# A change to a kernel

A Trainium2 kernel in Tile. Each change is traced through the code before it is run; then its result is given, and at the end why.

## The inputs

The reference program's inputs, by name, type and shape:

~~~text
L0_attn_x: float32 [1, 2048, 256]
L0_attn_W_qkv: float32 [256, 768]
L0_attn_W_o: float32 [256, 256]
L0_ffn_w_gate_up: float32 [2048, 256]
L0_ffn_w_proj: float32 [256, 1024]
L1_attn_Wq: float32 [256, 256]
L1_attn_bq: float32 [256]
L1_attn_Wk: float32 [256, 256]
L1_attn_bk: float32 [256]
L1_attn_Wv: float32 [256, 256]
L1_attn_bv: float32 [256]
L1_attn_Wo: float32 [256, 256]
L1_attn_bo: float32 [256]
L1_ffn_w_gate: float32 [256, 1024]
L1_ffn_w_up: float32 [256, 1024]
L1_ffn_w_down: float32 [1024, 256]
~~~

## The kernel

This version passes the check below. Lines that stand in the diff are not repeated here, as marked.

~~~python
from contextlib import ExitStack
import numpy as np
import concourse.bass as bass
import concourse.tile as tile
from concourse import mybir
from concourse._compat import with_exitstack
from concourse.masks import make_identity
F32 = mybir.dt.float32
BF16 = mybir.dt.bfloat16
AF = mybir.ActivationFunctionType
ALU = mybir.AluOpType
AX = mybir.AxisListType
PSUM = bass.MemoryType.PSUM
P = 128
S = 2048
E = 256
DC = E // P
H = 16
D = E // H
SLOT = 32
G = 4
F = 1024
FC = F // P
CH = 512
NCH = S // CH
T = CH // P
MASK = -1.0e30
RB = D
RM = D + 1
@with_exitstack
def macaron_kernel(ctx: ExitStack, tc: tile.TileContext, a, out):
    nc = tc.nc
    cpool = ctx.enter_context(tc.tile_pool(name="const", bufs=1))
# ... lines 34 to 48 stand in the diff
        nc.sync.dma_start(
            out=x, in_=a["xT"][:, c * CH : (c + 1) * CH].rearrange("(dc p) s -> p dc s", p=P)
        )
# ... lines 52 to 70 stand in the diff
    ones_m = cpool.tile([P, P], F32, name="ones_m")
    nc.vector.memset(ones_m, 1.0)
    half_m = cpool.tile([P, P], BF16, name="half_m")
    nc.vector.memset(half_m, 0.0)
    nc.vector.memset(half_m[0:64, 0:64], 1.0)
    nc.vector.memset(half_m[64:128, 64:128], 1.0)
    eps_ln = cpool.tile([P, 1], F32, name="eps_ln")
    nc.vector.memset(eps_ln, 1e-5)
    eps_rms = cpool.tile([P, 1], F32, name="eps_rms")
    nc.vector.memset(eps_rms, float(np.finfo(np.float32).eps))
    den_m = cpool.tile([P, P], F32, name="den_m")
    nc.sync.dma_start(out=den_m, in_=a["den_m"])
    slope4 = cpool.tile([P, H], F32, name="slope4")
    nc.sync.dma_start(out=slope4, in_=a["slope4"])
    base4 = cpool.tile([P, NCH, H], F32, name="base4")
    nc.sync.dma_start(out=base4, in_=a["base4"])
    alibi = cpool.tile([P, H, T * NCH], F32, name="alibi")
    nc.sync.dma_start(out=alibi, in_=a["alibi"])
    jcol = cpool.tile([P, S // P], F32, name="jcol")
    nc.sync.dma_start(out=jcol, in_=a["jcol"])
    cos_t = cpool.tile([P, S // P, D], F32, name="cos_t")
# ... lines 92 to 99 stand in the diff
        aw = qp.tile([P, 512], BF16, tag="aw", name=f"aw{i}")
# ... lines 101 to 107 stand in the diff
        big = qp.tile([P, 512], BF16, tag="big", name=f"big{i}")
        nc.vector.scalar_tensor_tensor(big, sc, 257.0 / 512.0, aw, ALU.mult, ALU.is_lt)
        q = qp.tile([P, 512], BF16, tag="q", name=f"q{i}")
        nc.vector.tensor_tensor(q, big, sg, ALU.mult)
        wh = qp.tile([P, 512], BF16, tag="wh", name=f"wh{i}")
        nc.vector.tensor_tensor(wh, q, sc, ALU.mult)
        df = qp.tile([P, 512], BF16, tag="df", name=f"df{i}")
        nc.vector.tensor_tensor(df, wh, wb, ALU.subtract)
        wq = qp.tile([P, 512], BF16, tag="wq", name=f"wq{i}")
        nc.vector.tensor_tensor(wq, wb, df, ALU.add)
        nc.scalar.copy(dst, wq)
    with tc.tile_pool(name="quant_raw", bufs=4) as rp, tc.tile_pool(name="quant", bufs=2) as qp:
        i = 0
        for n in range(2 * F // 512):
            for dc in range(DC):
                raw = rp.tile([P, 512], F32, tag="raw", name=f"rawg{dc}{n}")
                nc.sync.dma_start(
                    out=raw, in_=a["w_gu0"][dc * P : (dc + 1) * P, n * 512 : (n + 1) * 512]
                )
                quantize(raw, wgu0[:, dc, n * 512 : (n + 1) * 512], qp, i)
                i += 1
        for n in range(FC // 2):
            raw = rp.tile([P, 2, E], F32, tag="raw", name=f"rawp{n}")
            nc.sync.dma_start(
                out=raw,
                in_=a["w_p0"][n * 2 * P : (n + 1) * 2 * P, :].rearrange("(fc p) d -> p fc d", p=P),
            )
            quantize(
                raw.rearrange("p f d -> p (f d)"),
                wp0[:, 2 * n : 2 * n + 2, :].rearrange("p f d -> p (f d)"),
                qp,
                i,
            )
            i += 1
    def load_attn(layer):
        wqkv = wpool.tile([P, DC, 3 * E], F32, tag="wqkv", name=f"wqkv{layer}")
        nc.scalar.dma_start(
            out=wqkv, in_=a[f"w_qkv{layer}"].rearrange("(dc p) f -> p dc f", p=P)
        )
        wo = wpool.tile([P, G, E], F32, tag="wo", name=f"wo{layer}")
# ... lines 148 to 164 stand in the diff
        nc.vector.tensor_tensor(
            xc, x, pm.unsqueeze(1).to_broadcast([P, DC, CH]), ALU.subtract
# ... lines 167 to 184 stand in the diff
                    pg[:, half, :],
                    lhsT=wgu[:, dc, half * F + f * P : half * F + (f + 1) * P],
                    rhs=xn[:, dc, :],
                    start=dc == 0,
# ... lines 189 to 210 stand in the diff
            nc.scalar.activation(sl, pg[:, 0, :], AF.Silu)
            nc.vector.tensor_tensor(h[:, f, :], sl, pg[:, 1, :], ALU.mult)
            sq = hp.tile([P, CH], F32, tag="sq", bufs=3, name=f"sq_{name}_{f}")
            nc.gpsimd.tensor_tensor(sq, h[:, f, :], h[:, f, :], ALU.mult)
            nc.tensor.matmul(pss, lhsT=ones_m, rhs=sq, start=f == 0, stop=f == FC - 1)
# ... lines 216 to 226 stand in the diff
            hr = hp.tile([P, 4, CH], F32, tag="hr", bufs=2, name=f"hr_{name}_{q}")
            for r in range(4):
                pg = gate_up(xn, wgu1, 4 * q + r, f"{name}_{q}{r}")
                sl = hp.tile([P, CH], F32, tag="sl", bufs=3, name=f"sl_{name}_{q}{r}")
                nc.scalar.activation(sl, pg[:, 0, :], AF.Silu)
                nc.vector.tensor_tensor(hr[:, r, :], sl, pg[:, 1, :], ALU.mult)
            ab = hp.tile([P, 4, CH], F32, tag="ab", bufs=2, name=f"ab_{name}_{q}")
            nc.scalar.activation(ab, hr, AF.Abs)
            ge = hp.tile([P, 6, CH], BF16, tag="ge", bufs=2, name=f"ge_{name}_{q}")
            at = 0
            for m in range(3):
                n = 3 - m
                nc.vector.tensor_tensor(
                    ge[:, at : at + n, :],
                    ab[:, m : m + 1, :].to_broadcast([P, n, CH]),
                    ab[:, m + 1 : 4, :],
                    ALU.is_ge,
                )
                at += n
            ct = hp.tile([P, 4, CH], BF16, tag="ct", bufs=2, name=f"ct_{name}_{q}")
            nc.vector.tensor_tensor(ct[:, 0, :], ge[:, 0, :], ge[:, 1, :], ALU.add)
            nc.vector.tensor_tensor(ct[:, 0, :], ct[:, 0, :], ge[:, 2, :], ALU.add)
            nc.vector.tensor_tensor(ct[:, 1, :], ge[:, 0, :], ge[:, 3, :], ALU.subtract)
            nc.vector.tensor_tensor(ct[:, 1, :], ct[:, 1, :], ge[:, 4, :], ALU.subtract)
            nc.vector.tensor_tensor(ct[:, 2:4, :], ge[:, 1:3, :], ge[:, 3:5, :], ALU.add)
            nc.vector.tensor_tensor(ct[:, 2, :], ct[:, 2, :], ge[:, 5, :], ALU.subtract)
            nc.vector.tensor_tensor(ct[:, 3, :], ct[:, 3, :], ge[:, 5, :], ALU.add)
            for r, (bound, op) in enumerate(
                ((2.0, ALU.is_ge), (-1.0, ALU.is_le), (0.0, ALU.is_le), (1.0, ALU.is_le))
            ):
# ... lines 257 to 309 stand in the diff
                                stop=layer == 0 and dc == DC - 1,
# ... lines 311 to 344 stand in the diff
                                qk[:, :, 1 - o :: 2],
# ... lines 346 to 514 stand in the diff
        ) as hp:
            for c in range(NCH):
                one(c, lp, hp, f"{name}_{c}")
# ... lines 518 to 524 stand in the diff
    for c in range(NCH):
        nc.sync.dma_start(
            out=out[:, c * CH : (c + 1) * CH].rearrange("(dc p) s -> p dc s", p=P), in_=xs[c]
        )
def _constants():
    f32 = np.float32
    slopes = (2.0 ** (-8.0 / np.arange(1, H + 1))).astype(f32)
    den = np.zeros((P, P), f32)
    for r in range(P):
        den[r // SLOT * SLOT + D, r] = 1.0
    base = (np.arange(NCH) * CH + CH // 2).astype(f32)
    p = np.arange(P)[:, None, None]
    off = np.arange(T * NCH)[None, None, :]
    rel = (p + P * (off - (NCH - 1) * T) - CH // 2).astype(f32)
    theta = np.power(10000.0, -(np.arange(0, D, 2) / D)).astype(f32).repeat(2)
    angles = np.arange(S, dtype=f32)[:, None] * theta[None, :]
    sign = np.tile(np.array([-1.0, 1.0], f32), D // 2)
    def by_tile(v):
        return np.ascontiguousarray(v.reshape(S // P, P, D).transpose(1, 0, 2))
    return {
        "den_m": den,
        "slope4": np.tile(4 * slopes, (P, 1)),
        "base4": np.tile((4 * slopes)[None, :] * base[:, None], (P, 1, 1)),
        "alibi": np.ascontiguousarray(slopes[None, :, None] * rel),
        "jcol": np.ascontiguousarray(np.arange(S, dtype=f32).reshape(S // P, P).T),
        "cos": by_tile(np.cos(angles)),
        "sin": by_tile(np.sin(angles) * sign),
    }
def _slots(w):
    out = np.zeros((H, SLOT, w.shape[1]), w.dtype)
    out[:, :D] = w.reshape(H, D, -1)
    return out.reshape(H * SLOT, -1)
def kernel(**inputs):
    import concourse.bacc as _bacc
    import concourse.tile as _tile
    from concourse import mybir as _mybir
    from concourse.bass_utils import run_bass_kernel_spmd as _run
    v = {k: np.asarray(x) for k, x in inputs.items()}
    def grouped(w):
        return w.reshape(FC // 4, P, 4, -1).transpose(0, 2, 1, 3).reshape(F, -1)
    arrays = {
        "xT": v["L0_attn_x"][0].T,
        "w_gu0": v["L0_ffn_w_gate_up"].T,
        "w_p0": v["L0_ffn_w_proj"].T,
        "w_qkv0": v["L0_attn_W_qkv"],
        "w_o0": _slots(v["L0_attn_W_o"]),
        "w_gu1": np.concatenate(
            [grouped(v["L1_ffn_w_gate"].T).T, grouped(v["L1_ffn_w_up"].T).T], axis=1
        ),
        "w_d1": grouped(v["L1_ffn_w_down"]),
        "w_qkv1": np.concatenate(
            [v["L1_attn_Wq"].T, v["L1_attn_Wk"].T, v["L1_attn_Wv"].T], axis=1
        ),
        "b_qkv1": np.concatenate([v["L1_attn_bq"], v["L1_attn_bk"], v["L1_attn_bv"]])[None, :],
        "w_o1": _slots(v["L1_attn_Wo"].T),
        "b_o1": v["L1_attn_bo"].reshape(DC, P).T,
    }
    arrays.update(_constants())
    arrays = {f"in_{k}": np.ascontiguousarray(x) for k, x in arrays.items()}
    nc = _bacc.Bacc("TRN2", target_bir_lowering=False, num_devices=1)
    args = {
        k[3:]: nc.dram_tensor(k, x.shape, _mybir.dt.from_np(x.dtype), kind="ExternalInput").ap()
        for k, x in arrays.items()
    }
    out = nc.dram_tensor("out_dram", (E, S), F32, kind="ExternalOutput").ap()
    with _tile.TileContext(nc) as tc:
        macaron_kernel(tc, args, out)
    r = _run(nc, [arrays], core_ids=[0])
    return np.ascontiguousarray(r.results[0]["out_dram"].T)[None]
~~~

## The check

Each version is built for the chip and then run in the instruction-level simulator with its race detector on. The run must end, and the outputs must be finite and agree with the reference within bounds. A version can fail by a data race, a semaphore race, a deadlock, NaN or inf, wrong values, a read of memory that it has not written, or a refusal by the build. The simulator fills memory that was never written with NaN and refuses most reads of bytes that still belong to an earlier tile. Tile gives a tile its slot at its first write; tiles of one tag take their slots in the order in which the code first writes them, while other ready work may be reordered; a deadlock over slots is found when the kernel is built. The race detector takes semaphore waits and drains, with what follows from them, as order. Queue order serves between TensorE's matmuls and transposes, except in the row-tile case below; on another engine it does not order a compute instruction's write after an earlier compute instruction's read, whatever the distance. It also counts as data races, when nothing orders them, two engines on one PSUM bank and 32-partition quadrant, reads included; two matmuls from different row tiles of one tiling mode into one bank and quadrant; and two Pool instructions in which different Q7 cores both read or both write the same 16 partitions, the cores being counted from each operand's start partition. A wait on an engine's compute instruction covers its earlier compute instructions. Most reads of SBUF or PSUM bytes last written under another tensor's name are refused, padding included.

## Change 1, to the kernel above

~~~diff
--- before.py
+++ after.py
@@ -34,15 +34,14 @@
     wpool = ctx.enter_context(tc.tile_pool(name="weights", bufs=1))
     xpool = ctx.enter_context(tc.tile_pool(name="x", bufs=1))
     ps2 = ctx.enter_context(tc.tile_pool(name="ps2", bufs=2, space=PSUM))
+    ps3 = ctx.enter_context(tc.tile_pool(name="ps3", bufs=3, space=PSUM))
     ps1 = ctx.enter_context(tc.tile_pool(name="ps1", bufs=1, space=PSUM))
-    def ps_a(name):
-        return ps2.tile([P, 2, CH], F32, tag="a", name=name)
-    def ps_b(name):
-        return ps1.tile([P, 2, CH], F32, tag="b", name=name)
-    def ps_c(name):
-        return ps1.tile([P, CH], F32, tag="c", name=name)
-    def ps_d(name):
-        return ps1.tile([P, CH], F32, tag="d", name=name)
+    def ps_pair(name):
+        return ps2.tile([P, 2, CH], F32, tag="pair", name=name)
+    def ps_one(name):
+        return ps3.tile([P, CH], F32, tag="one", name=name)
+    def ps_acc(name):
+        return ps1.tile([P, CH], F32, tag="acc", name=name)
     xs = []
     for c in range(NCH):
         x = xpool.tile([P, DC, CH], F32, tag=f"x{c}", name=f"x{c}")
@@ -52,19 +51,11 @@
         xs.append(x)
     ident = cpool.tile([P, P], F32, name="ident")
     make_identity(nc, ident)
-    identb = cpool.tile([P, P], BF16, name="identb")
-    nc.vector.tensor_copy(identb, ident)
-    mask_qk = cpool.tile([P, P], BF16, name="mask_qk")
-    nc.gpsimd.memset(mask_qk, 0.0)
+    mask_w = cpool.tile([P, CH], F32, name="mask_w")
+    nc.gpsimd.memset(mask_w, 0.0)
     nc.gpsimd.affine_select(
-        out=mask_qk, in_=mask_qk, compare_op=ALU.is_ge, fill=MASK, base=0,
-        pattern=[[-1, P]], channel_multiplier=1,
-    )
-    mask_kq = cpool.tile([P, P], BF16, name="mask_kq")
-    nc.gpsimd.memset(mask_kq, 0.0)
-    nc.gpsimd.affine_select(
-        out=mask_kq, in_=mask_kq, compare_op=ALU.is_ge, fill=MASK, base=0,
-        pattern=[[1, P]], channel_multiplier=-1,
+        out=mask_w[:, CH - P : CH], in_=mask_w[:, CH - P : CH], compare_op=ALU.is_ge, fill=MASK,
+        base=0, pattern=[[-1, P]], channel_multiplier=1,
     )
     mean_m = cpool.tile([P, P], F32, name="mean_m")
     nc.vector.memset(mean_m, 1.0 / E)
@@ -92,8 +83,10 @@
     nc.sync.dma_start(out=cos_t, in_=a["cos"])
     sin_t = cpool.tile([P, S // P, D], F32, name="sin_t")
     nc.sync.dma_start(out=sin_t, in_=a["sin"])
-    wgu0 = wpool.tile([P, DC, 2 * F], F32, name="wgu0")
-    wp0 = wpool.tile([P, FC, E], F32, name="wp0")
+    ffn0_scope = ExitStack()
+    w0pool = ffn0_scope.enter_context(tc.tile_pool(name="weights0", bufs=1, side="right"))
+    wgu0 = w0pool.tile([P, DC, 2 * F], F32, name="wgu0")
+    wp0 = w0pool.tile([P, FC, E], F32, name="wp0")
     def quantize(raw, dst, qp, i):
         wb = qp.tile([P, 512], BF16, tag="wb", name=f"wb{i}")
         nc.vector.tensor_copy(wb, raw)
@@ -101,7 +94,7 @@
         nc.scalar.activation(aw, wb, AF.Abs)
         sg = qp.tile([P, 512], BF16, tag="sg", name=f"sg{i}")
         nc.scalar.activation(sg, wb, AF.Sign)
-        ps = ps_a(f"psq{i}")[:, 0, :]
+        ps = ps_one(f"psq{i}")
         nc.tensor.matmul(ps, lhsT=half_m, rhs=aw, start=True, stop=True)
         sc = qp.tile([P, 512], BF16, tag="sc", name=f"sc{i}")
         nc.vector.tensor_scalar(sc, ps, 1.0 / 64.0, 1e-8, ALU.mult, ALU.max)
@@ -148,17 +141,13 @@
         nc.scalar.dma_start(out=wo, in_=a[f"w_o{layer}"].rearrange("(g p) d -> p g d", p=P))
         return wqkv, wo
     attn_w = {0: load_attn(0)}
-    wgu1 = wpool.tile([P, DC, 2 * F], F32, name="wgu1")
-    nc.gpsimd.dma_start(out=wgu1, in_=a["w_gu1"].rearrange("(dc p) f -> p dc f", p=P))
-    wd1 = wpool.tile([P, FC, E], F32, name="wd1")
-    nc.gpsimd.dma_start(out=wd1, in_=a["w_d1"].rearrange("(fc p) d -> p fc d", p=P))
     b_qkv = wpool.tile([1, 3 * E], F32, name="b_qkv")
     nc.gpsimd.dma_start(out=b_qkv, in_=a["b_qkv1"])
     b_o = wpool.tile([P, DC], F32, name="b_o")
     nc.gpsimd.dma_start(out=b_o, in_=a["b_o1"])
-    def layernorm(c, lp, name, bufs=2):
+    def layernorm_pieces(c, lp, name, bufs=1):
         x = xs[c]
-        pm = ps_d(f"pm_{name}")
+        pm = ps_one(f"pm_{name}")
         for dc in range(DC):
             nc.tensor.matmul(pm, lhsT=mean_m, rhs=x[:, dc, :], start=dc == 0, stop=dc == DC - 1)
         xc = lp.tile([P, DC, CH], F32, tag="xc", bufs=bufs, name=f"xc_{name}")
@@ -167,18 +156,27 @@
         )
         xn = lp.tile([P, DC, CH], F32, tag="xn", bufs=bufs, name=f"xn_{name}")
         nc.scalar.activation(xn, xc, AF.Square)
-        pv = ps_d(f"pv_{name}")
+        yield
+        pv = ps_one(f"pv_{name}")
         for dc in range(DC):
             nc.tensor.matmul(pv, lhsT=mean_m, rhs=xn[:, dc, :], start=dc == 0, stop=dc == DC - 1)
-        sd = lp.tile([P, CH], F32, tag="rd", bufs=bufs, name=f"sd_{name}")
+        sd = lp.tile([P, CH], F32, tag="sd", bufs=bufs, name=f"sd_{name}")
         nc.scalar.activation(sd, pv, AF.Sqrt, bias=eps_ln)
         nc.vector.reciprocal(sd, sd)
         nc.vector.tensor_tensor(
             xn, xc, sd.unsqueeze(1).to_broadcast([P, DC, CH]), ALU.mult
         )
+        yield
         return xn
+    def layernorm(c, lp, name):
+        pieces = layernorm_pieces(c, lp, name, bufs=2)
+        while True:
+            try:
+                next(pieces)
+            except StopIteration as end:
+                return end.value
     def gate_up(xn, wgu, f, name):
-        pg = ps_a(f"pg_{name}")
+        pg = ps_pair(f"pg_{name}")
         for half in range(2):
             for dc in range(DC):
                 nc.tensor.matmul(
@@ -189,22 +187,21 @@
                     stop=dc == DC - 1,
                 )
         return pg
-    def down(h, w, name):
-        po = ps_b(f"po_{name}")
-        for dc in range(DC):
-            for f in range(FC):
-                nc.tensor.matmul(
-                    po[:, dc, :],
-                    lhsT=w[:, f, dc * P : (dc + 1) * P],
-                    rhs=h[:, f, :],
-                    start=f == 0,
-                    stop=f == FC - 1,
-                )
+    def down(h, w, dc, name):
+        po = ps_one(f"po_{name}_{dc}")
+        for f in range(FC):
+            nc.tensor.matmul(
+                po,
+                lhsT=w[:, f, dc * P : (dc + 1) * P],
+                rhs=h[:, f, :],
+                start=f == 0,
+                stop=f == FC - 1,
+            )
         return po
     def ffn0(c, lp, hp, name):
         xn = layernorm(c, lp, name)
         h = hp.tile([P, FC, CH], F32, tag="h", name=f"h_{name}")
-        pss = ps_c(f"pss_{name}")
+        pss = ps_acc(f"pss_{name}")
         for f in range(FC):
             pg = gate_up(xn, wgu0, f, f"{name}_{f}")
             sl = hp.tile([P, CH], F32, tag="sl", bufs=3, name=f"sl_{name}_{f}")
@@ -216,11 +213,15 @@
         inv = hp.tile([P, CH], F32, tag="inv", bufs=2, name=f"inv_{name}")
         nc.scalar.activation(inv, pss, AF.Sqrt, bias=eps_rms, scale=1.0 / F)
         nc.vector.reciprocal(inv, inv)
-        po = down(h, wp0, name)
-        y = hp.tile([P, DC, CH], F32, tag="y", bufs=1, name=f"y_{name}")
-        nc.vector.tensor_tensor(y, po, inv.unsqueeze(1).to_broadcast([P, DC, CH]), ALU.mult)
-        nc.vector.scalar_tensor_tensor(xs[c], y, 0.5, xs[c], ALU.mult, ALU.add)
+        for dc in range(DC):
+            po = down(h, wp0, dc, name)
+            y = hp.tile([P, CH], F32, tag="y", bufs=2, name=f"y_{name}_{dc}")
+            nc.vector.tensor_tensor(y, po, inv, ALU.mult)
+            nc.vector.scalar_tensor_tensor(
+                xs[c][:, dc, :], y, 0.5, xs[c][:, dc, :], ALU.mult, ALU.add
+            )
     def ffn1(c, lp, hp, name):
+        wgu1, wd1 = w1
         xn = layernorm(c, lp, name)
         h = hp.tile([P, FC, CH], F32, tag="h", name=f"h_{name}")
         for q in range(FC // 4):
@@ -257,53 +258,61 @@
                 nc.vector.scalar_tensor_tensor(
                     h[:, 4 * q + r, :], ct[:, r, :], bound, hr[:, r, :], op, ALU.mult
                 )
-        po = down(h, wd1, name)
-        nc.vector.scalar_tensor_tensor(xs[c], po, 0.5, xs[c], ALU.mult, ALU.add)
+        for dc in range(DC):
+            po = down(h, wd1, dc, name)
+            nc.vector.scalar_tensor_tensor(
+                xs[c][:, dc, :], po, 0.5, xs[c][:, dc, :], ALU.mult, ALU.add
+            )
     def attention(layer):
         wqkv, wo = attn_w[layer]
+        VW = D + 1
+        engines = {
+            mybir.EngineType.PE,
+            mybir.EngineType.Activation,
+            mybir.EngineType.DVE,
+            mybir.EngineType.Pool,
+        }
         with ExitStack() as st:
             kv = st.enter_context(tc.tile_pool(name=f"kv{layer}", bufs=1))
             ap = st.enter_context(tc.tile_pool(name=f"at{layer}", bufs=2))
+            st.enter_context(tc.manual_schedule(engines=engines))
             kT = [
                 kv.tile([P, G, CH], F32, tag=f"kT{c}", name=f"kT{layer}_{c}") for c in range(NCH)
             ]
             va = [
-                kv.tile([P, T, H, SLOT], F32, tag=f"va{c}", name=f"va{layer}_{c}")
+                kv.tile([P, T, H * VW + SLOT - VW], F32, tag=f"va{c}", name=f"va{layer}_{c}")
                 for c in range(NCH)
             ]
             qtok = [
-                kv.tile([P, T, 4, SLOT], F32, tag=f"qt{g}", name=f"qt{layer}_{g}")
-                for g in range(G)
+                kv.tile([P, T, H, SLOT], F32, tag=f"qt{i}", name=f"qt{layer}_{i}") for i in range(2)
             ]
             ktok = [kv.tile([P, H, SLOT], F32, tag=f"kt{i}", name=f"kt{layer}_{i}") for i in range(2)]
             for c in range(NCH):
                 nc.gpsimd.memset(va[c], 1.0)
-            for g in range(G):
-                nc.gpsimd.memset(qtok[g], 0.0)
             for i in range(2):
+                nc.gpsimd.memset(qtok[i], 0.0)
                 nc.gpsimd.memset(ktok[i], 0.0)
                 nc.gpsimd.memset(ktok[i][:, :, RM : RM + 1], 1.0)
-            def project(c):
-                xn = layernorm(c, ap, f"a{layer}_{c}", bufs=1)
-                qT = [
-                    ap.tile([P, CH], F32, tag=f"qT{g}", bufs=1, name=f"qT{layer}_{c}_{g}")
-                    for g in range(G)
-                ]
-                for g in range(G):
-                    nc.gpsimd.memset(qtok[g][:, :, :, RM : RM + 1], 0.0)
-                    if layer == 0:
-                        nc.gpsimd.tensor_copy(
-                            qtok[g][:, :, :, RB],
-                            slope4[:, 4 * g : 4 * g + 4].unsqueeze(1).to_broadcast([P, T, 4]),
-                        )
+            qTs = {}
+            qMs = {}
+            yTs = {}
+            def prep(c):
+                xn = yield from layernorm_pieces(c, ap, f"a{layer}_{c}")
+                qt = qtok[c % 2]
+                qT = ap.tile([P, G, CH], F32, tag="qT", bufs=2, name=f"qT{layer}_{c}")
+                qTs[c] = qT
+                nc.gpsimd.memset(qt[:, :, :, RM : RM + 1], 0.0)
+                if layer == 0:
+                    for t in range(T):
+                        nc.gpsimd.tensor_copy(qt[:, t, :, RB], slope4)
                 for t in range(T):
                     tt = c * T + t
                     kt = ktok[tt % 2]
-                    pp = ps_a(f"pp{layer}_{tt}")
-                    for j, (lo, hi) in enumerate(((0, 2 * E), (2 * E, 3 * E))):
+                    def project(lo, hi):
+                        pp = ps_one(f"pp{layer}_{tt}_{lo}")[:, 0 : hi - lo]
                         for dc in range(DC):
                             nc.tensor.matmul(
-                                pp[:, j, 0 : hi - lo],
+                                pp,
                                 lhsT=xn[:, dc, t * P : (t + 1) * P],
                                 rhs=wqkv[:, dc, lo:hi],
                                 start=dc == 0,
@@ -311,34 +320,29 @@
                             )
                         if layer == 1:
                             nc.tensor.matmul(
-                                pp[:, j, 0 : hi - lo],
+                                pp,
                                 lhsT=ones_m[0:1, :],
                                 rhs=b_qkv[:, lo:hi],
                                 start=False,
                                 stop=True,
                             )
-                    nc.scalar.copy(
-                        va[c][:, t, :, 0:D], pp[:, 1, 0:E].rearrange("p (h d) -> p h d", d=D)
-                    )
-                    qk = pp[:, 0, :].rearrange("p (h d) -> p h d", d=D)
+                        return pp
+                    qk = project(0, 2 * E).rearrange("p (h d) -> p h d", d=D)
                     if layer == 0:
                         nc.gpsimd.tensor_copy(
                             kt[:, :, RB], jcol[:, tt : tt + 1].to_broadcast([P, H])
                         )
-                        for g in range(G):
-                            nc.vector.tensor_copy(
-                                qtok[g][:, t, :, 0:D], qk[:, 4 * g : 4 * g + 4, :]
-                            )
+                        nc.scalar.copy(qt[:, t, :, 0:D], qk[:, 0:H, :])
                         nc.scalar.copy(kt[:, :, 0:D], qk[:, H : 2 * H, :])
                     else:
-                        direct = ap.tile([P, 2 * H, D], F32, tag="y", name=f"rc{tt}")
+                        direct = ap.tile([P, 2 * H, D], F32, tag="rc", bufs=1, name=f"rc{tt}")
                         nc.vector.tensor_tensor(
                             direct,
                             qk,
                             cos_t[:, tt, :].unsqueeze(1).to_broadcast([P, 2 * H, D]),
                             ALU.mult,
                         )
-                        turned = ap.tile([P, 2 * H, D], F32, tag="rd", bufs=1, name=f"rs{tt}")
+                        turned = ap.tile([P, 2 * H, D], F32, tag="rs", bufs=1, name=f"rs{tt}")
                         for o in range(2):
                             nc.vector.tensor_tensor(
                                 turned[:, :, o::2],
@@ -346,169 +350,276 @@
                                 sin_t[:, tt, o::2].unsqueeze(1).to_broadcast([P, 2 * H, D // 2]),
                                 ALU.mult,
                             )
-                        for g in range(G):
-                            hs = slice(4 * g, 4 * g + 4)
-                            nc.gpsimd.tensor_tensor(
-                                qtok[g][:, t, :, 0:D], direct[:, hs, :], turned[:, hs, :], ALU.add
-                            )
                         nc.gpsimd.tensor_tensor(
                             kt[:, :, 0:D], direct[:, H:, :], turned[:, H:, :], ALU.add
                         )
-                    pt = ps_b(f"pt{layer}_{tt}").rearrange("p a (g s) -> p a g s", g=G)
+                        nc.gpsimd.tensor_tensor(
+                            qt[:, t, :, 0:D], direct[:, 0:H, :], turned[:, 0:H, :], ALU.add
+                        )
+                    yield
+                    pv = project(2 * E, 3 * E)
+                    nc.scalar.copy(
+                        va[c][:, t, 0 : H * VW].rearrange("p (h d) -> p h d", d=VW)[:, :, 0:D],
+                        pv.rearrange("p (h d) -> p h d", d=D),
+                    )
+                    yield
+                    pt = ps_one(f"ptk{layer}_{tt}").rearrange("p (g s) -> p g s", g=G)
                     for g in range(G):
                         nc.tensor.transpose(
-                            pt[:, 0, g, :],
+                            pt[:, g, :],
                             kt[:, 4 * g : 4 * g + 4, :].rearrange("p h s -> p (h s)"),
                             ident,
                         )
+                    nc.scalar.copy(kT[c][:, :, t * P : (t + 1) * P], pt)
+                    yield
+                    pt = ps_one(f"ptq{layer}_{tt}").rearrange("p (g s) -> p g s", g=G)
                     for g in range(G):
                         nc.tensor.transpose(
-                            pt[:, 1, g, :], qtok[g][:, t].rearrange("p h s -> p (h s)"), ident
-                        )
-                    nc.scalar.copy(kT[c][:, :, t * P : (t + 1) * P], pt[:, 0])
-                    for g in range(G):
-                        nc.vector.tensor_copy(qT[g][:, t * P : (t + 1) * P], pt[:, 1, g, :])
-                return qT
-            def maxima(c, g, qT):
-                mx = ap.tile([P, T, 4, NCH], F32, tag="mx", name=f"mx{layer}_{c}_{g}")
-                for t in range(T):
-                    for kc in range(c + 1):
-                        w = (t + 1) * P if kc == c else CH
-                        for hp in range(2):
-                            pq = ps_b(f"pq{layer}_{c}_{g}_{t}_{kc}_{hp}")
-                            for i in range(2):
-                                r0 = (2 * hp + i) * SLOT
-                                nc.tensor.matmul(
-                                    pq[:, i, 0:w],
-                                    lhsT=qT[g][r0 : r0 + SLOT, t * P : (t + 1) * P],
-                                    rhs=kT[kc][r0 : r0 + SLOT, g, 0:w],
-                                    start=True,
-                                    stop=kc < c,
-                                )
-                            if kc == c:
-                                for i in range(2):
-                                    nc.tensor.matmul(
-                                        pq[:, i, w - P : w],
-                                        lhsT=identb,
-                                        rhs=mask_qk,
-                                        start=False,
-                                        stop=True,
-                                    )
-                            nc.vector.tensor_reduce(
-                                mx[:, t, 2 * hp : 2 * hp + 2, kc : kc + 1],
-                                pq[:, :, 0:w],
-                                AX.X,
-                                ALU.max,
-                            )
-                neg = ap.tile([P, T, 4], F32, tag="neg", name=f"neg{layer}_{c}_{g}")
-                nc.vector.tensor_reduce(neg, mx[:, :, :, 0 : c + 1], AX.X, ALU.max, negate=True)
+                            pt[:, g, :],
+                            qt[:, t, 4 * g : 4 * g + 4, :].rearrange("p h s -> p (h s)"),
+                            ident,
+                        )
+                    nc.scalar.copy(qT[:, :, t * P : (t + 1) * P], pt)
+                    yield
+            mxs = {}
+            def mx_unit(n, t, kc, slots):
+                c, g = divmod(n, G)
+                if n not in mxs:
+                    mxs[n] = ap.tile([P, T, 4, NCH], F32, tag="mx", name=f"mx{layer}_{n}")
+                mx = mxs[n]
+                w = (t + 1) * P if kc == c else CH
+                for hh in slots:
+                    r0 = hh * SLOT
+                    pq = ps_one(f"pq{layer}_{n}_{t}_{kc}_{hh}")[:, 0:w]
+                    nc.tensor.matmul(
+                        pq,
+                        lhsT=qTs[c][r0 : r0 + SLOT, g, t * P : (t + 1) * P],
+                        rhs=kT[kc][r0 : r0 + SLOT, g, 0:w],
+                        start=True,
+                        stop=True,
+                    )
+                    to = mx[:, t, hh, kc : kc + 1]
+                    if kc < c:
+                        nc.vector.tensor_reduce(to, pq, AX.X, ALU.max)
+                    else:
+                        junk = ap.tile(
+                            [P, CH], BF16, tag="junk", bufs=1, name=f"jk{layer}_{n}_{t}_{hh}"
+                        )
+                        nc.vector.tensor_tensor_reduce(
+                            out=junk[:, 0:w],
+                            in0=pq,
+                            in1=mask_w[:, CH - w : CH],
+                            scale=1.0,
+                            scalar=MASK,
+                            op0=ALU.add,
+                            op1=ALU.max,
+                            accum_out=to,
+                        )
+            def mx_end(n):
+                c, g = divmod(n, G)
+                hs = slice(4 * g, 4 * g + 4)
+                qt = qtok[c % 2]
+                neg = ap.tile([P, T, 4], F32, tag="neg", name=f"neg{layer}_{n}")
+                nc.vector.tensor_reduce(
+                    neg, mxs.pop(n)[:, :, :, 0 : c + 1], AX.X, ALU.max, negate=True
+                )
                 if layer == 0:
                     nc.gpsimd.tensor_tensor(
-                        qtok[g][:, :, :, RM],
+                        qt[:, :, hs, RM],
                         neg,
-                        base4[:, c, 4 * g : 4 * g + 4].unsqueeze(1).to_broadcast([P, T, 4]),
+                        base4[:, c, hs].unsqueeze(1).to_broadcast([P, T, 4]),
                         ALU.add,
                     )
-                    nc.gpsimd.memset(qtok[g][:, :, :, RB : RB + 1], 0.0)
+                    nc.gpsimd.memset(qt[:, :, hs, RB : RB + 1], 0.0)
                 else:
-                    nc.gpsimd.tensor_copy(qtok[g][:, :, :, RM], neg)
-                pt = ps_d(f"ptm{layer}_{c}_{g}")
+                    nc.gpsimd.tensor_copy(qt[:, :, hs, RM], neg)
+            def mx_turn(n):
+                c, g = divmod(n, G)
+                pt = ps_one(f"ptm{layer}_{n}")
                 for t in range(T):
                     nc.tensor.transpose(
                         pt[:, t * P : (t + 1) * P],
-                        qtok[g][:, t].rearrange("p h s -> p (h s)"),
+                        qtok[c % 2][:, t, 4 * g : 4 * g + 4, :].rearrange("p h s -> p (h s)"),
                         ident,
                     )
-                qM = ap.tile([P, CH], F32, tag="qM", name=f"qM{layer}_{c}_{g}")
+                qM = ap.tile([P, CH], F32, tag="qM", bufs=3, name=f"qM{layer}_{n}")
                 nc.scalar.copy(qM, pt)
-                return qM
-            def attend(c, g, qM, yT):
-                pav = ps_c(f"pav{layer}_{c}_{g}")
-                last = c * T + T - 1
-                for kb in range(last + 1):
-                    kc, t = divmod(kb, T)
-                    lo = t * P if kc == c else 0
-                    pTs = []
-                    for hp in range(2):
-                        pst = ps_a(f"pst{layer}_{c}_{g}_{kb}_{hp}")
-                        for i in range(2):
-                            r0 = (2 * hp + i) * SLOT
-                            nc.tensor.matmul(
-                                pst[:, i, lo:CH],
-                                lhsT=kT[kc][r0 : r0 + SLOT, g, t * P : (t + 1) * P],
-                                rhs=qM[r0 : r0 + SLOT, lo:CH],
-                                start=True,
-                                stop=kc < c,
-                            )
-                        if kc == c:
-                            for i in range(2):
-                                nc.tensor.matmul(
-                                    pst[:, i, lo : lo + P],
-                                    lhsT=identb,
-                                    rhs=mask_kq,
-                                    start=False,
-                                    stop=True,
-                                )
-                        pT = ap.tile([P, 2, CH], F32, tag="pT", bufs=3, name=f"pT{layer}_{c}_{g}_{kb}_{hp}")
-                        if layer == 0:
-                            off = kb - c * T + (NCH - 1) * T
-                            for i in range(2):
-                                h = 4 * g + 2 * hp + i
-                                nc.scalar.activation(
-                                    pT[:, i, lo:CH],
-                                    pst[:, i, lo:CH],
-                                    AF.Exp,
-                                    bias=alibi[:, h, off : off + 1],
-                                    scale=0.25,
-                                )
-                        else:
-                            nc.scalar.activation(
-                                pT[:, :, lo:CH], pst[:, :, lo:CH], AF.Exp, scale=0.25
-                            )
-                        pTs.append(pT)
-                    for hh in range(4):
-                        nc.tensor.matmul(
-                            pav[hh * SLOT : (hh + 1) * SLOT, lo:CH],
-                            lhsT=va[kc][:, t, 4 * g + hh, :],
-                            rhs=pTs[hh // 2][:, hh % 2, lo:CH],
-                            start=kb == 0,
-                            stop=kb == last,
-                        )
-                y = ap.tile([P, CH], F32, tag="y", name=f"y{layer}_{c}_{g}")
-                nc.scalar.copy(y, pav)
-                pden = ps_d(f"pden{layer}_{c}_{g}")
+                qMs[n] = qM
+            def st_pair(n, kb, hp):
+                c, g = divmod(n, G)
+                kc, t = divmod(kb, T)
+                lo = t * P if kc == c else 0
+                ps = ps_pair(f"pst{layer}_{n}_{kb}_{hp}")
+                for i in range(2):
+                    r0 = (2 * hp + i) * SLOT
+                    nc.tensor.matmul(
+                        ps[:, i, lo:CH],
+                        lhsT=kT[kc][r0 : r0 + SLOT, g, t * P : (t + 1) * P],
+                        rhs=qMs[n][r0 : r0 + SLOT, lo:CH],
+                        start=True,
+                        stop=True,
+                    )
+                pT = ap.tile([P, 2, CH], F32, tag="pT", bufs=5, name=f"pT{layer}_{n}_{kb}_{hp}")
+                if layer == 0:
+                    off = kb - c * T + (NCH - 1) * T
+                    for i in range(2):
+                        h = 4 * g + 2 * hp + i
+                        nc.scalar.activation(
+                            pT[:, i, lo:CH],
+                            ps[:, i, lo:CH],
+                            AF.Exp,
+                            bias=alibi[:, h, off : off + 1],
+                            scale=0.25,
+                        )
+                else:
+                    nc.scalar.activation(pT[:, :, lo:CH], ps[:, :, lo:CH], AF.Exp, scale=0.25)
+                if kc == c:
+                    nc.gpsimd.affine_select(
+                        out=pT[:, :, lo : lo + P], in_=pT[:, :, lo : lo + P],
+                        compare_op=ALU.is_ge, fill=0.0, base=0,
+                        pattern=[[0, 2], [1, P]], channel_multiplier=-1,
+                    )
+                return pT
+            def av_part(n, kb, pTs, acc, part):
+                c, g = divmod(n, G)
+                kc, t = divmod(kb, T)
+                lo = t * P if kc == c else 0
+                mid = (lo + CH) // 2 if CH - lo > CH // 2 else CH
+                a, b = ((lo, mid), (mid, CH))[part]
+                if a == b:
+                    return
+                for hh in range(4):
+                    v0 = (4 * g + hh) * VW
+                    nc.tensor.matmul(
+                        acc[hh * SLOT : (hh + 1) * SLOT, a:b],
+                        lhsT=va[kc][:, t, v0 : v0 + SLOT],
+                        rhs=pTs[hh // 2][:, hh % 2, a:b],
+                        start=kb == 0 and part == 0,
+                        stop=kb == (c + 1) * T - 1,
+                        skip_group_check=True,
+                    )
+            def sums_end(n, acc):
+                y = ap.tile([P, CH], F32, tag="y", name=f"y{layer}_{n}")
+                nc.scalar.copy(y, acc)
+                return y
+            def divide(n, y):
+                c, g = divmod(n, G)
+                if g == 0:
+                    yTs[c] = ap.tile([P, G, CH], F32, tag="yT", bufs=1, name=f"yT{layer}_{c}")
+                pden = ps_one(f"pden{layer}_{n}")
                 nc.tensor.matmul(pden, lhsT=den_m, rhs=y, start=True, stop=True)
-                rd = ap.tile([P, CH], F32, tag="rd", bufs=1, name=f"rd{layer}_{c}_{g}")
+                rd = ap.tile([P, CH], F32, tag="rd", bufs=1, name=f"rd{layer}_{n}")
                 nc.vector.reciprocal(rd, pden)
-                nc.gpsimd.tensor_tensor(yT[:, g, :], y, rd, ALU.mult)
-            for c in range(NCH):
-                qT = project(c)
-                yT = ap.tile([P, G, CH], F32, tag="yT", bufs=1, name=f"yT{layer}_{c}")
+                nc.gpsimd.tensor_tensor(yTs[c][:, g, :], y, rd, ALU.mult)
+            def output(c, dc):
+                po = ps_one(f"pwo{layer}_{c}_{dc}")
                 for g in range(G):
-                    qM = maxima(c, g, qT)
-                    attend(c, g, qM, yT)
-                po = ps_a(f"pwo{layer}_{c}")
-                for dc in range(DC):
-                    for g in range(G):
-                        nc.tensor.matmul(
-                            po[:, dc, :],
-                            lhsT=wo[:, g, dc * P : (dc + 1) * P],
-                            rhs=yT[:, g, :],
-                            start=g == 0,
-                            stop=g == G - 1,
-                        )
+                    nc.tensor.matmul(
+                        po,
+                        lhsT=wo[:, g, dc * P : (dc + 1) * P],
+                        rhs=yTs[c][:, g, :],
+                        start=g == 0,
+                        stop=g == G - 1,
+                    )
                 if layer == 0:
-                    nc.vector.tensor_tensor(xs[c], po, xs[c], ALU.add)
+                    nc.vector.tensor_tensor(xs[c][:, dc, :], po, xs[c][:, dc, :], ALU.add)
                 else:
-                    for dc in range(DC):
-                        nc.vector.scalar_tensor_tensor(
-                            xs[c][:, dc, :],
-                            po[:, dc, :],
-                            b_o[:, dc : dc + 1],
-                            xs[c][:, dc, :],
-                            ALU.add,
-                            ALU.add,
-                        )
+                    nc.vector.scalar_tensor_tensor(
+                        xs[c][:, dc, :], po, b_o[:, dc : dc + 1], xs[c][:, dc, :], ALU.add, ALU.add
+                    )
+            NG = NCH * G
+            LEAD = 3
+            mx_list = []
+            mx_cum = []
+            for n in range(NG):
+                c = n // G
+                mx_list += [(n, t, kc) for t in range(T) for kc in range(c + 1)]
+                mx_cum.append(len(mx_list))
+            at_list = []
+            at_cum = []
+            for n in range(NG):
+                at_cum.append(len(at_list))
+                at_list += [(n, kb) for kb in range((n // G + 1) * T)]
+            knots = [max(a - LEAD, -1) + 1e-6 * n for n, a in enumerate(at_cum)]
+            def target(i):
+                if i >= knots[-1]:
+                    return mx_cum[-1]
+                return int(np.interp(i, knots, mx_cum))
+            later = []
+            now = [0]
+            def at(steps, fn, *args):
+                later.append((now[0] + steps, fn, args))
+            def run_due(all_of=False):
+                while True:
+                    due = [x for x in later if all_of or x[0] <= now[0]]
+                    if not due:
+                        return
+                    later.remove(due[0])
+                    due[0][1](*due[0][2])
+            prepared = {}
+            def pull(c, k):
+                for _ in range(k):
+                    if c < NCH and c in prepared:
+                        if next(prepared[c], "end") == "end":
+                            del prepared[c]
+                            return
+            pos = [0]
+            def mx_next(slots):
+                n, t, kc = mx_list[pos[0]]
+                while n // G in prepared:
+                    pull(n // G, 1)
+                mx_unit(n, t, kc, slots)
+                if 3 in slots:
+                    pos[0] += 1
+                    if pos[0] == mx_cum[n]:
+                        mx_end(n)
+                        at(1, mx_turn, n)
+            prepared[0] = prep(0)
+            pull(0, 1000)
+            while pos[0] < target(-1):
+                mx_next((0, 1, 2, 3))
+                now[0] += 1
+                run_due()
+            acc = None
+            last = None
+            for i, (n, kb) in enumerate(at_list):
+                c, g = divmod(n, G)
+                if g == 0 and kb == 0 and c + 1 < NCH:
+                    prepared[c + 1] = prep(c + 1)
+                if n not in qMs:
+                    run_due(all_of=True)
+                more = target(i) - pos[0]
+                rate = -(-18 // (3 * (c + 1) * T))
+                pTs = [None, None]
+                pTs[1] = st_pair(n, kb, 1)
+                if more > 0:
+                    mx_next((0, 1))
+                if last:
+                    av_part(*last, 0)
+                pTs[0] = st_pair(n, kb, 0)
+                if more > 0:
+                    mx_next((2, 3))
+                if last:
+                    av_part(*last, 1)
+                    if last[0] != n:
+                        at(1, divide, last[0], sums_end(last[0], last[3]))
+                        if last[0] % G == G - 1:
+                            for dc in range(DC):
+                                at(3 + dc, output, last[0] // G, dc)
+                for _ in range(more - 1):
+                    mx_next((0, 1, 2, 3))
+                run_due()
+                pull(c + 1, rate)
+                if kb == 0:
+                    acc = ps_acc(f"pav{layer}_{n}")
+                last = (n, kb, pTs, acc)
+                now[0] += 1
+            av_part(*last, 0)
+            av_part(*last, 1)
+            divide(last[0], sums_end(last[0], last[3]))
+            run_due(all_of=True)
+            for dc in range(DC):
+                output(NCH - 1, dc)
     def feed_forward(one, name):
         with tc.tile_pool(name=f"ln_{name}", bufs=2) as lp, tc.tile_pool(
             name=f"h_{name}", bufs=2
@@ -518,7 +629,14 @@
     feed_forward(ffn0, "f0")
     attention(0)
     attn_w[1] = load_attn(1)
+    w1pool = ctx.enter_context(tc.tile_pool(name="weights1", bufs=1))
+    wgu1 = w1pool.tile([P, DC, 2 * F], F32, name="wgu1")
+    nc.gpsimd.dma_start(out=wgu1, in_=a["w_gu1"].rearrange("(dc p) f -> p dc f", p=P))
+    wd1 = w1pool.tile([P, FC, E], F32, name="wd1")
+    nc.gpsimd.dma_start(out=wd1, in_=a["w_d1"].rearrange("(fc p) d -> p fc d", p=P))
+    w1 = (wgu1, wd1)
     feed_forward(ffn0, "f1")
+    ffn0_scope.close()
     feed_forward(ffn1, "f2")
     attention(1)
     feed_forward(ffn1, "f3")
~~~

### Trace

1. Diff by hunk.
- PSUM: tags a, b, c, d become `pair` (2 bufs, 2 banks each), `one` (3 bufs), `acc` (1 buf).
- Constants: `identb`, `mask_qk`, `mask_kq` go; fp32 `mask_w` [128,512] comes.
- Layer-0 FFN weights move to a right-side pool.
- `quantize` uses `ps_one`.
- `wgu1`, `wd1` load later from `weights1`.
- Layernorm becomes a generator.
- `down` yields one bank per `dc`; `ffn0` and `ffn1` follow.
- Attention: `manual_schedule`, V packed at 17, `qtok` by chunk parity, a lookahead list of units, masking after Exp, products in two column parts, outputs per `dc`.
- Tail: `w1`, `ffn0_scope.close()`.

2. PSUM space. `pair` takes 2*2 = 4 banks, `one` 3, `acc` 1, which makes 8 of 8. It fits exactly. No printed line still calls `ps_a` to `ps_d`.

3. SBUF in layer-1 attention, the fullest point, in bytes per partition.
- Constants: 7872. x: 16384. `wpool`: 6144+4096+3072+32 = 13344. `weights1`: 24576.
- kv: kT 32768, va 4*4608 = 18432, qtok 16384, ktok 4096, total 71680.
- ap: xc 4096, xn 4096, sd 2048, qT 16384, rc 2048, rs 2048, mx 512, neg 128, qM 6144, junk 1024, pT 20480, y 4096, yT 8192, rd 2048, total 73344.
- The sum is 207200 against about 208 KiB. Layer 0 lacks rc and rs, so it is lower.

4. Pool nesting and names. Does closing `ffn0_scope` after opening `weights1` break stack order? One is `side="right"`, the other default, and the attention pools are closed by then. `w1` is assigned before the first `ffn1` call, so the closure finds it.

5. Packed V. The row is 16*17+15 = 287. Head 15 reads v0 = 255 to 287, in range. Columns 0:16 are V, column 16 is the memset 1.0, and columns 17:32 are the next head's V, or ones at the end. Accumulator row 16 is still the denominator and `den_m` picks it. Rows 17 to 31 are finite and meet zero rows of `_slots`. Harmless.

6. Split accumulation, with `start=kb == 0 and part == 0`. At kb=0, lo=0 and mid=256. Part 0 clears the bits of the bank in quadrant hh (the Trainium skill, PSUM: whole bank times the written quadrants), so part 1 without start overwrites columns 256:512. Each hh owns its quadrant, so no clear hits another head. On the diagonal, t=1 gives 128:320 and 320:512; t=2 gives 256:512 and an empty part, which returns; t=3 gives 384:512. All columns are covered. All four use 128 rows of K, so there is no row-tile conflict.

7. Row tiles in scores. `st_pair` puts rows r0 and r0+32 in separate banks i=0 and 1. Each `pq` has its own bank. Reuse of a bank waits for its ACT or DVE reader, which waited for the matmul. The bank is ordered across row tiles.

8. Lookahead by hand. `at_cum` starts 0,4,8,12,16; knots are -1, 1, 5, 9, 13 plus small terms. `target(-1)` = 4, so n=0 finishes before the loop; `mx_turn(0)` is due at now=4 and runs. At i=0, target is int(5.99) = 5 and more=1: slots 0,1 then 2,3 of one unit, with `pos` moving only on slot 3. n=1 completes at i=2 (now=6), its turn is due at 7, run at the end of i=3, before n=1 attends at i=4. Chunk 1 maxima start after knot 9, while `prep(1)` exists from i=0, and `while n // G in prepared` drains it first. Could `qTs[c]` be missing? In the middle, chunk c+1 starts after `at_cum[4c+3]-3`, past `at_cum[4c]`. At the end, `i >= knots[-1]` returns all units. The key exists.

9. Parity buffers. `prep(c+1)` overwrites `qtok[(c+1)%2]`, last read by `mx_turn` of chunk c-1. Chunk c's first qM, queued after those turns, exists before chunk c attends. `qT` with 2 bufs is safe by the same order. RM, and in layer 0 RB, are reset by `prep` before the transposes.

10. Slot waits against program order, since a fixed order could deadlock. pT: two old and two new live, 5 slots. acc: `sums_end` is evaluated at scheduling time, before the new `ps_acc` is written. y: divided one step later. yT(1) is first written at step 16+8+1 = 25, while output(0) runs at 19 and 20 (both counted in i). qM(n) reuses n-3, finished. Every `one` tile is read before its generator yields. No wait points forward.

11. Maximum with mask. `mask_w` keeps p-j >= 0 in its last 128 columns, and `mask_w[:, CH-w:CH]` aligns them with pq's last block. In0 is PSUM and in1 SBUF, so only one PSUM tensor. `accum_out` is fp32 in `mx`; bf16 `junk` is never read. All kc from 0 to c and all four slots of `mx` are written before `mx_end`. The Trainium skill does not say whether a builder check objects to the bf16 `out`.

12. Masking after Exp. Values above the diagonal are no longer pushed to -1e30. Can Exp overflow? Layer 0's head 15 has slope 2^-0.5 = 0.707. For query 0 and key 127 of a diagonal block, the exponent is 0.707*127 = 89.8 plus a q·k difference from the self key, minus the excess of the true maximum over the self score. fp32 Exp overflows above 88.7, so inf is likely in a few cells of `pT`.

13. Does that inf reach a matmul? `affine_select(... fill=0.0, pattern=[[0, 2], [1, P]], channel_multiplier=-1)` covers both halves and columns lo:lo+P, keeps j-p >= 0, and selects instead of multiplying, so future cells become 0. Columns beyond lo+P have no future key. `av_part` reads pT only afterward, through Tile's dependency. Outputs stay finite; only a finiteness check on the intermediate Exp result would object, and no printed line decides that.

14. Output and FFN. `po` per `dc` is [P,CH] and meets `inv` [P,CH] and `xs[c][:, dc, :]`; shapes agree. `output` follows all four divides of its chunk, because each divide is queued before it and falls due earlier. The last chunk's outputs follow `run_due(all_of=True)`.

15. Gpsimd operands. All are SBUF and start at partition 0, so cores keep their own partitions; `affine_select` never names PSUM. The internals of `manual_schedule` are not printed; steps 8 to 10 show the written order is consistent.

16. Weighing. Space, slots, accumulation bits and lookahead order close. The riskiest new access is the read of `pT` after an overflowing Exp, closed for the outputs by `fill=0.0`. A refusal of the transient inf remains the chief doubt, with the bf16 `junk` next. The forecast is a pass.

Verdict before the run: it passes the check (chance of passing: 70 in 100).

### Result

The version produced NaN or inf.

~~~text
NonfiniteError: dt.float32@pst0_3_0_1_1791_set+512:[[1024, 128], [1, 512]]_acted has 2 nonfinite elements, 0.0030517578125%
~~~

## Trying a fix

Step 12 found this: `pst0_3_0_1` is layer 0, n=3, kb=0, hp=1, and +512 selects i=1, hence head 15; 2 of 65536 Exp results are nonfinite. Step 13's `fill=0.0` comes too late. The select must precede Exp; placed on `pT`, it stays on Pool, outside PSUM.

~~~diff
--- before.py
+++ after.py
@@ -461,4 +461,13 @@
                     )
                 pT = ap.tile([P, 2, CH], F32, tag="pT", bufs=5, name=f"pT{layer}_{n}_{kb}_{hp}")
+                src = ps
+                if kc == c:
+                    nc.scalar.copy(pT[:, :, lo:CH], ps[:, :, lo:CH])
+                    nc.gpsimd.affine_select(
+                        out=pT[:, :, lo : lo + P], in_=pT[:, :, lo : lo + P],
+                        compare_op=ALU.is_ge, fill=MASK, base=0,
+                        pattern=[[0, 2], [1, P]], channel_multiplier=-1,
+                    )
+                    src = pT
                 if layer == 0:
                     off = kb - c * T + (NCH - 1) * T
@@ -467,5 +476,5 @@
                         nc.scalar.activation(
                             pT[:, i, lo:CH],
-                            ps[:, i, lo:CH],
+                            src[:, i, lo:CH],
                             AF.Exp,
                             bias=alibi[:, h, off : off + 1],
@@ -473,11 +482,5 @@
                         )
                 else:
-                    nc.scalar.activation(pT[:, :, lo:CH], ps[:, :, lo:CH], AF.Exp, scale=0.25)
-                if kc == c:
-                    nc.gpsimd.affine_select(
-                        out=pT[:, :, lo : lo + P], in_=pT[:, :, lo : lo + P],
-                        compare_op=ALU.is_ge, fill=0.0, base=0,
-                        pattern=[[0, 2], [1, P]], channel_multiplier=-1,
-                    )
+                    nc.scalar.activation(pT[:, :, lo:CH], src[:, :, lo:CH], AF.Exp, scale=0.25)
                 return pT
             def av_part(n, kb, pTs, acc, part):
~~~

Future keys reach Exp as -1e30 and give 0, while allowed exponents stay at or below about 0, since the row maximum is subtracted. No tile is added, so space totals hold. The new risk is order: ScalarE copies, Pool selects, then ScalarE rewrites `pT` in place; each wait points backward in program order, so no deadlock should follow. Later layers and phases have not yet been shown to pass, which leaves some doubt. Chance of passing: 83 in 100.

The patched version passed the check.

The patch cures the fault: future cells are set to `MASK` before Exp, and the run passed, though not on a chip. "The select must precede Exp" is too strong: the first kernel, which passed, adds its mask in PSUM before Exp and needs no select there. Given up is the direct Exp from PSUM on diagonal blocks: ScalarE copies all of `lo:CH` there, and Exp waits for Pool. Both layers share it.

## Why change 1 failed

The check lists "NaN or inf" as a fault, and the run shows that it covers an activation's result, not just the outputs. Before the change, the first kernel added `mask_kq` in PSUM ahead of Exp, so no future key's score reached Exp unmasked. By the code, `fill=0.0` replaces those cells before `av_part` reads them, so only the checker appears to object; no chip run is shown.

The trace in hindsight. Step 12 had the arithmetic right. Step 13 named the very check that fired, "a finiteness check on the intermediate Exp result", and held that "no printed line decides that". But the printed check lists "NaN or inf" as a fault of its own, beside the demand that "the outputs must be finite", and step 13 did not weigh that. The false step is 16: it left "A refusal of the transient inf" as "the chief doubt" and forecast a pass.

Step 13 was right that the select covers every future cell before the products, but that argues only for finite outputs. The printed `slopes`, the removed `mask_kq` matmuls and the order of `nc.scalar.activation` before `affine_select` were enough to predict a likely inf in the Exp result before the run; that the simulator refuses it there is shown by the message.

A recount of the bytes in step 3 and of the steps in 8 and 10 agrees. The bf16 `junk` that step 11 questioned stays in the patched version, so it was no fault under this check.

To carry over. When a causal mask moves from before Exp to after it, bound the exponent of the masked cells against about 88.7. In layer 0 it is the ALiBi slope times the distance to the future key, plus the scaled q·k difference from the self key, less the excess of the row maximum over the self score; without ALiBi the q·k terms remain. Under a check that also refuses inf on the way, a later select to zero does not excuse the overflow.
